# A change to a kernel

A Trainium2 kernel in raw Bass for eight cores. Each change is traced through the code before it is run; then its result is given, and at the end why.

## The inputs

From the reference program:

~~~python
kernel_name = 'mk_conv_preact_d4_conv_nhwc256_r4_4f69e1'
~~~

The reference program's inputs, by name, type and shape, before any split over the cores:

~~~text
x: float32 [2, 64, 64, 64]
L0_conv_kernel: float32 [3, 3, 2, 32, 64]
L0_conv_bias: float32 [64]
L1_conv_W: float32 [64, 64]
L2_conv_W: float32 [64, 64]
L3_conv_W_in: float32 [256, 64]
L3_conv_conv_w: float32 [128, 1, 4]
L3_conv_conv_b: float32 [128]
L3_conv_W_out: float32 [64, 128]
~~~

## The kernel

This version passes the check below. Parts that the changes do not touch are left out, as marked.

~~~python
from contextlib import ExitStack
import concourse.bass as bass
from concourse import mybir
F32 = mybir.dt.float32
F16 = mybir.dt.float16
U32 = mybir.dt.uint32
ALU = mybir.AluOpType
ACT = mybir.ActivationFunctionType
CORES = 8
B, IMG, C = 2, 64, 64
SHARES = CORES // B
T = IMG * IMG
HALVES = 2
HC = HALVES * C
HT = T // HALVES
HROWS = IMG // HALVES
QT = T // SHARES
SEAMS = SHARES
CTX = C // 2
LAYERS = 2
BANK = 512
CHUNKS = HT // BANK
TILES = T // 128
HTILES = HT // 128
DI = 128
TAPS = 4
GN_EPS = 1e-5
SIM_EPS = 1e-12
XN_SCALE = 256.0
P_SCALE = 2.0 ** 14
RELU_SCALE = P_SCALE ** 0.5 / XN_SCALE ** 2
T_SCALE = 16.0
EXPONENT = 0x7F800000
STEP_TILES = 4
GROUPS = T // BANK
PCOLS = STEP_TILES * BANK
COLUMNS = 2
def blocks_in_order():
    order = []
    for g in range(0, GROUPS, COLUMNS):
        own = range(g, g + COLUMNS)
        inner = [(a, q) for a in own for q in own if q <= a]
        if g:
            inner.sort(key=lambda block: block[0] == block[1])
        order += inner + [(a, q) for a in range(g + COLUMNS, GROUPS) for q in own]
    return order
BLOCKS = blocks_in_order()
STEPS = len(BLOCKS)
TURNED = [step for step, (a, g) in enumerate(BLOCKS) if a != g]
AHEAD = 2
TURN_LAG = 2
R_SLOTS, P_SLOTS, H_SLOTS, TURN_SLOTS = 2, 3, 3, 4
PAIRS = (0, 2)
Y_BANKS, Z_BANKS = (4, 5), (6, 7)
PARTIALS = [(g, a) for g in range(0, GROUPS, COLUMNS) for a in range(g + COLUMNS, GROUPS)]
def is_turned(step):
    return 0 <= step < STEPS and BLOCKS[step][0] != BLOCKS[step][1]
def turned_before(step):
    return sum(k < step for k in TURNED)
def partial_of(step):
    a, g = BLOCKS[step]
    first = g - g % COLUMNS
    return PARTIALS.index((first, a)) if a >= first + COLUMNS else None
def sum_order():
    order = []
    for step in range(STEPS + TURN_LAG):
        if is_turned(step - TURN_LAG):
            a, g = BLOCKS[step - TURN_LAG]
            n = partial_of(step - TURN_LAG)
            order.append(("turned", step - TURN_LAG, ("y", a) if n is None else ("z", n)))
        if step < STEPS:
            order.append(("direct", step, ("y", BLOCKS[step][1])))
    return order
SUMS = sum_order()
FIRST_SUM = {to: (kind, step) for kind, step, to in reversed(SUMS)}
LAST_SUM = {to: (kind, step) for kind, step, to in SUMS}
def emptied_after(to):
    kind, step = LAST_SUM[to]
    return min(step + (TURN_LAG if kind == "turned" else 0) + 1, STEPS - 1)
CROSSED = 2
NORMED = (slice(0, BANK), slice(BANK, 2 * BANK), slice(2 * BANK, HT))
SPREAD_BANKS = (4, 5)
VBATCH = 4
VALUE_BATCHES = HTILES // VBATCH
ROWS = BANK // IMG
LEAD = TAPS
STRIP_ROWS = HROWS + 2
TAP_ROWS = {0: 0, 2: CTX, 1: 2 * CTX}
CENTRE_ROW = 3 * CTX
NORM_PACK = 4
LAST_ROW = (HTILES // NORM_PACK - 1) * HALVES
CONST_WIDTHS = (128, HC, 128, LAST_ROW + 32, SEAMS)
START_WARM = 13
WARM_PRODUCTS = ((0, 11), (10, 3), (6, 8), (10, 12))
OWN = 4
PIECE = QT // OWN
def half_of(h):
    return slice(h * C, (h + 1) * C)
def chunk(n):
    return slice(n * BANK, (n + 1) * BANK)
def own_piece(n):
    return slice(n * PIECE, (n + 1) * PIECE)
def strip_part(n):
    return 0 if n == 0 else n * ROWS + 2, (n + 1) * ROWS + 2
STRIP_INNER = slice(1, IMG - 1)
STRIP_EDGES = (
    (slice(TAP_ROWS[0], TAP_ROWS[0] + CTX), slice(IMG - 1, IMG)),
    (slice(TAP_ROWS[2], TAP_ROWS[2] + CTX), slice(0, 1)),
    (slice(TAP_ROWS[1], CENTRE_ROW + CTX), slice(0, IMG, IMG - 1)),
)
class Chain:
    def __init__(self, eng, sem):
        self.eng, self.sem, self.n = eng, sem, 0
    def link(self, ins):
        self.n += 1
        ins.then_inc(self.sem, 1)
        self.eng.wait_ge(self.sem, self.n)
def build(nc, x, x_strips, constants, conv_k, conv_b, w1, w2, w_in, dw_w, dw_b, w_out, out):
    with ExitStack() as ctx:
        def sb(name, shape, dt=F32):
            return ctx.enter_context(nc.sbuf_tensor(name, shape, dt))
        def sem(name):
            return ctx.enter_context(nc.semaphore(name))
        X = sb("X", [HC, HT])
        Xn = sb("Xn", [HC, HT])
        Hn, Hsq = sb("Hn", [HC, HT]), sb("Hsq", [HC, HT])
        XS = sb("XS", [128, T], F16)
        XR = sb("XR", [128, T], F16)
        TS = sb("TS", [128, HALVES, HTILES, 2 * C], F16)
        consts = sb("consts", [128, sum(CONST_WIDTHS)])
        starts = [sum(CONST_WIDTHS[:i]) for i in range(len(CONST_WIDTHS))]
        ident, quad_mean, strip_mean, tile_rows, mask = (
            consts[:, a:a + n] for a, n in zip(starts, CONST_WIDTHS))
        ones = sb("ones", [128, 128])
        conv_w = sb("conv_w", [128, 3, C])
        conv_seam = sb("conv_seam", [128, 2, SEAMS, C])
        conv_bias = sb("conv_bias", [HC, 1])
        w_diag = sb("w_diag", [HC, LAYERS, HC])
        w_sq = sb("w_sq", [HC, LAYERS, HC])
        w_pow = sb("w_pow", [HC, LAYERS, HC])
        w_scaled = sb("w_scaled", [HC, LAYERS, HC])
        y_unscale = sb("y_unscale", [HC, LAYERS])
        w_in_nat = sb("w_in_nat", [DI, 2, C])
        w_out_nat = sb("w_out_nat", [C, DI])
        dw = sb("dw", [DI, TAPS])
        dw_bias = sb("dw_bias", [DI, 1])
        w_taps_nat = sb("w_taps_nat", [DI, TAPS, C])
        w_taps = sb("w_taps", [128, 2, DI])
        gate_abs = sb("gate_abs", [DI, C])
        gate_max = sb("gate_max", [DI, 1])
        gate_pow = sb("gate_pow", [DI, 1])
        gate_inv = sb("gate_inv", [DI, 1])
        gate_unscale = sb("gate_unscale", [DI, 1])
        gate_nat = sb("gate_nat", [DI, C])
        gate_t = sb("gate_t", [C, DI])
        gate_hi = sb("gate_hi", [2 * C, DI], F16)
        gate_lo = sb("gate_lo", [2 * C, DI], F16)
        w_outT = sb("w_outT", [DI, C])
        bn = sb("bn", [HC, CHUNKS, 6])
        mv = sb("mv", [HC, 2])
        gmean = sb("gmean", [HC, 1])
        dev2 = sb("dev2", [HC, 1])
        eps, unread = sb("eps", [HC, 1]), sb("unread", [HC, 1])
        gvar = sb("gvar", [HC, 1])
        gstd = sb("gstd", [HC, 1])
        rstd0 = sb("rstd0", [HC, 1])
        newton = sb("newton", [HC, 1])
        rhalf = sb("rhalf", [HC, 1])
        mhalf = sb("mhalf", [HC, 1])
        rstd = sb("rstd", [HC, 1])
        nshift = sb("nshift", [HC, 1])
        row_of = sb("row_of", [128, HTILES, HC])
        n2, nrm, nrt, inv = (sb(n, [128, 128]) for n in ("n2", "nrm", "nrt", "inv"))
        TW = sb("TW", [128, HALVES, HTILES, C])
        Rr = [sb(f"R{i}", [128, PCOLS])[:] for i in range(R_SLOTS)]
        Th = [sb(f"Th{i}", [128, PCOLS], F16)[:] for i in range(TURN_SLOTS)]
        Tl = [sb(f"Tl{i}", [128, PCOLS], F16)[:] for i in range(TURN_SLOTS)]
        Pp = [sb(f"P{i}", [128, PCOLS])[:] for i in range(P_SLOTS)]
        Ph = [sb(f"Ph{i}", [128, PCOLS], F16)[:] for i in range(H_SLOTS)]
        Pl = [sb(f"Pl{i}", [128, PCOLS], F16)[:] for i in range(H_SLOTS)]
        strips = sb("strips", [128, HALVES, STRIP_ROWS, IMG])
        strip = [strips[:, h] for h in range(HALVES)]
        seq = sb("seq", [2 * C, LEAD + QT])
        before = sb("before", [HC, TAPS - 1])
        Hs = sb("Hs", [2 * C, QT], F16)
        Su = [Xn[:, own_piece(n)] for n in range(OWN)]
        Sz = [Xn[:, own_piece(OWN + n)] for n in range(OWN)]
        Yg = [Hsq[:, own_piece(n)] for n in range(OWN)]
        PS = ctx.enter_context(nc.psum_tensor("PS", [128, 8, BANK], F32))
        def value_sums(v):
            return PS[:, v, :].rearrange("p (k h d) -> p h k d", h=HALVES, d=C)
        consts_loaded, conv_w_loaded, sim_w_loaded, ssm_w_loaded = (
            sem(n) for n in ("consts_loaded", "conv_w_loaded", "sim_w_loaded", "ssm_w_loaded"))
        x_loaded = [sem(f"x_loaded{n}") for n in range(CHUNKS)]
        strip_loaded = [sem(f"strip_loaded{n}") for n in range(CHUNKS)]
        row_of_zeroed, rows_of_ready = sem("row_of_zeroed"), sem("rows_of_ready")
        ones_ready, zeros_ready, seam_w_ready = sem("ones_ready"), sem("zeros_ready"), sem("seam_w_ready")
        dve_step, epi_step = sem("dve_step"), sem("epi_step")
        wsq_ready, wnorm_ready, wstd_in, wstd_ready, wscaled_ready = (
            sem(n) for n in ("wsq_ready", "wnorm_ready", "wstd_in", "wstd_ready", "wscaled_ready"))
        wgate_ready, gate_lo_ready = sem("wgate_ready"), sem("gate_lo_ready")
        wtaps_ready, wtapsT_ready, w_last_ready = sem("wtaps_ready"), sem("wtapsT_ready"), sem("w_last_ready")
        stats_ready, gmean_ready, dev2_ready, gvar_ready, std_ready, norm_ready = (
            sem(n) for n in ("stats_ready", "gmean_ready", "dev2_ready", "gvar_ready", "std_ready", "norm_ready"))
        strip_dve_ready, strip_act_ready, conv_ready, x_updated = (
            sem(n) for n in ("strip_dve_ready", "strip_act_ready", "conv_ready", "x_updated"))
        h_ready, hsq_ready, hsq_last_ready, n2_ready, n2max_ready, nrm_ready, inv_ready = (
            sem(n) for n in ("h_ready", "hsq_ready", "hsq_last_ready", "n2_ready", "n2max_ready", "nrm_ready", "inv_ready"))
        bc_ready, xn_ready = sem("bc_ready"), sem("xn_ready")
# ... lines 210 to 213 left out
        t_ready, thi_ready, tlo_ready = sem("t_ready"), sem("thi_ready"), sem("tlo_ready")
        s_ready, relu_done, sq_done, ph_done, pl_ready, pv_done, turned_used, x_added, y_used, z_used, tw_ready = (
            sem(n) for n in ("s_ready", "relu_done", "sq_done", "ph_done", "pl_ready", "pv_done", "turned_used", "x_added",
                             "y_used", "z_used", "tw_ready"))
        turned = [sem(f"turned{i}") for i in range(TURN_SLOTS)]
        def nth_turned(layer, step):
            return layer * len(TURNED) + turned_before(step)
        def wait_turned(eng, n):
            eng.wait_ge(turned[n % TURN_SLOTS], 32 * (n // TURN_SLOTS + 1))
        def wait_weights_used(eng, layer, step):
            if is_turned(step):
                eng.wait_ge(pl_ready, nth_turned(layer, step) + 1)
            else:
                eng.wait_ge(pv_done, layer * STEPS + step + 1)
        def wait_summed(eng, layer, to):
            kind, step = LAST_SUM[to]
            if kind == "turned":
                eng.wait_ge(turned_used, nth_turned(layer, step) + 1)
            else:
                eng.wait_ge(pv_done, layer * STEPS + step + 1)
        before_normed, before_ready, seq_first_ready, seq_second_ready, h_hi_ready, h_lo_ready = (
            sem(n) for n in ("before_normed", "before_ready", "seq_first_ready", "seq_second_ready", "h_hi_ready",
# ... lines 236 to 238 left out
        ZEROS = 5
        CONV_LOADS = 7
        block = ctx.enter_context(nc.Block())
        @block.sync
        def _(sp):
# ... lines 244 to 268 left out
            for layer in range(LAYERS):
# ... lines 270 to 275 left out
                for step in TURNED:
                    n = nth_turned(layer, step)
                    slot = n % TURN_SLOTS
                    if n >= TURN_SLOTS:
                        sp.wait_ge(turned_used, n - TURN_SLOTS + 1)
                    for part_ready, part, to in ((ph_done, Ph, Th), (pl_ready, Pl, Tl)):
                        sp.wait_ge(part_ready, n + 1)
                        sp.dma_start_transpose(to[slot].rearrange("p (k r) -> p k r", r=128),
                                               part[n % H_SLOTS]).then_inc(turned[slot], 16)
            for n in range(OWN):
                sp.wait_ge(x_final, n + 1)
# ... lines 287 to 327 left out
        def _(act):
            def group_std(done):
                act.wait_ge(gmean_ready, done)
                nc.scalar.activation(dev2[:], PS[:, 6, 0:1], ACT.Square, bias=mv[:, 0:1], scale=-1.0).then_inc(dev2_ready, 1)
                act.wait_ge(gvar_ready, done)
                nc.scalar.activation(gstd[:], PS[:, 4, 0:1], ACT.Sqrt, bias=eps[:]).then_inc(std_ready, 1)
# ... lines 334 to 344 left out
            for layer in range(LAYERS):
# ... lines 346 to 369 left out
                def relu(step):
                    at = layer * STEPS + step
                    if at >= R_SLOTS:
                        act.wait_ge(sq_done, at - R_SLOTS + 1)
                    for e in range(2):
                        bank = PAIRS[(at * 2 + e) % len(PAIRS)]
                        act.wait_ge(s_ready, at * 2 + e + 1)
                        nc.scalar.activation(Rr[at % R_SLOTS][:, e * 2 * BANK:(e + 1) * 2 * BANK],
                                             PS[:, bank:bank + 2, :].rearrange("p z n -> p (z n)"),
                                             ACT.Relu, scale=RELU_SCALE).then_inc(relu_done, 1)
                def square(step):
                    at = layer * STEPS + step
                    act.wait_ge(relu_done, at * 2 + 2)
                    if at >= P_SLOTS:
                        wait_weights_used(act, *divmod(at - P_SLOTS, STEPS))
                    nc.scalar.activation(Pp[at % P_SLOTS], Rr[at % R_SLOTS], ACT.Square).then_inc(sq_done, 1)
                relu(0)
                for step in range(STEPS):
                    if step + 1 < STEPS:
                        relu(step + 1)
                    square(step)
# ... lines 391 to 403 left out
        def _(dve):
# ... lines 405 to 414 left out
            def group_norm(done, mean_column=0):
                nc.vector.bn_aggr(mv[:], bn[:].rearrange("p n s -> p (n s)")).then_inc(stats_ready, 1)
                dve.wait_ge(dev2_ready, done)
                nc.vector.tensor_copy(gmean[:], PS[:, 6, mean_column:mean_column + 1])
                dve.wait_ge(std_ready, done)
                nc.vector.reciprocal(rstd0[:], gstd[:])
                link(nc.vector.tensor_scalar(gvar[:], PS[:, 4, 0:1], GN_EPS, None, ALU.add))
                nc.vector.scalar_tensor_tensor(out=newton[:], in0=rstd0[:], scalar=rstd0[:, 0:1], in1=gvar[:],
                                               op0=ALU.mult, op1=ALU.mult)
                nc.vector.tensor_scalar(rhalf[:], rstd0[:], -0.5, None, ALU.mult)
                link(nc.vector.scalar_tensor_tensor(out=mhalf[:], in0=gmean[:], scalar=0.5, in1=rstd0[:],
                                                    op0=ALU.mult, op1=ALU.mult))
                nc.vector.scalar_tensor_tensor(out=rstd[:], in0=newton[:], scalar=-3.0, in1=rhalf[:],
                                               op0=ALU.add, op1=ALU.mult)
                nc.vector.scalar_tensor_tensor(out=nshift[:], in0=newton[:], scalar=-3.0, in1=mhalf[:],
                                               op0=ALU.add, op1=ALU.mult).then_inc(norm_ready, 1)
            def normalised(out_, in_, rows):
                return nc.vector.tensor_scalar(out_, in_, gmean[rows, 0:1], rstd[rows, 0:1], ALU.subtract, ALU.mult)
            group_norm(1, mean_column=1)
            dve.wait_ge(norm_ready, 1)
# ... lines 435 to 443 left out
            def scale_value_weights():
                flat = "p l n -> p (l n)"
                dve.wait_ge(wnorm_ready, 1)
                nc.vector.tensor_scalar(w_pow[:].rearrange(flat), PS[:, 4, 0:LAYERS * HC], 1e-30, None,
                                        ALU.max).then_inc(wstd_in, 1)
                dve.wait_ge(wstd_ready, 1)
                bits = w_pow[:].rearrange(flat).bitcast(U32)
                link(nc.vector.tensor_scalar(bits, bits, EXPONENT, None, ALU.bitwise_and))
                mirrored = w_sq[:].rearrange(flat).bitcast(U32)
                link(nc.vector.tensor_scalar(mirrored, bits, EXPONENT, None, ALU.bitwise_xor))
                nc.vector.scalar_tensor_tensor(out=w_scaled[:], in0=w_diag[:], scalar=T_SCALE / 2, in1=w_sq[:],
                                               op0=ALU.mult, op1=ALU.mult).then_inc(wscaled_ready, 1)
            def output_scales():
                dve.wait_ge(wscaled_ready, 1)
                for l in range(LAYERS):
                    ins = nc.vector.scalar_tensor_tensor(out=w_sq[:, l, :], in0=w_pow[:, l, :],
                                                         scalar=1.0 / (T_SCALE * P_SCALE), in1=ident,
                                                         op0=ALU.mult, op1=ALU.mult)
                link(ins)
                link(nc.vector.tensor_reduce(out=y_unscale[:], in_=w_sq[:], axis=mybir.AxisListType.X, op=ALU.add))
            def last_weights():
                dve.wait_ge(ssm_w_loaded, 16 * 4)
                for i in range(TAPS):
                    ins = nc.vector.tensor_scalar(w_taps_nat[:, i, :], w_in_nat[:, 0, :], dw[:, TAPS - 1 - i:TAPS - i], None,
                                                  ALU.mult)
                ins.then_inc(wtaps_ready, 1)
                gate = w_in_nat[:, 1, :]
                link(nc.vector.scalar_tensor_tensor(out=gate_abs[:], in0=gate, scalar=-1.0, in1=gate, op0=ALU.mult,
                                                    op1=ALU.max))
                link(nc.vector.tensor_reduce(out=gate_max[:], in_=gate_abs[:], axis=mybir.AxisListType.X, op=ALU.max))
                link(nc.vector.tensor_scalar(gate_pow[:], gate_max[:], 1e-30, None, ALU.max))
                bits = gate_pow[:].bitcast(U32)
                link(nc.vector.tensor_scalar(bits, bits, EXPONENT, None, ALU.bitwise_and))
                link(nc.vector.reciprocal(gate_inv[:], gate_pow[:]))
                nc.vector.tensor_scalar(gate_unscale[:], gate_pow[:], 1.0 / (T_SCALE * XN_SCALE), None, ALU.mult)
                nc.vector.tensor_scalar(gate_nat[:], gate, gate_inv[:, 0:1], T_SCALE, ALU.mult, ALU.mult).then_inc(
                    wgate_ready, 1)
            def split_gate():
                dve.wait_ge(w_last_ready, 1)
                for half in (half_of(0), half_of(1)):
                    nc.vector.tensor_tensor(gate_lo[half, :], gate_t[:], gate_hi[0:C, :], ALU.subtract).then_inc(
                        gate_lo_ready, 1)
            dve.wait_ge(conv_w_loaded, 16 * CONV_LOADS)
            for n in range(CHUNKS):
                dve.wait_ge(conv_ready, n + 1)
                nc.vector.scalar_tensor_tensor(out=X[:, chunk(n)], in0=PS[:, n, :], scalar=conv_bias[:, 0:1],
                                               in1=X[:, chunk(n)], op0=ALU.add, op1=ALU.add).then_inc(x_updated, 1)
                dve.wait_ge(x_updated, n + 1)
                ins = nc.vector.bn_stats(bn[:, n, :], X[:, chunk(n)])
                if n == 0:
                    scale_value_weights()
            link(ins)
            added = 0
            for layer in range(LAYERS):
                group_norm(layer + 2)
                dve.wait_ge(norm_ready, layer + 2)
                for cols in NORMED:
                    normalised(Hn[:, cols], X[:, cols], slice(0, HC)).then_inc(h_ready, 1)
                dve.wait_ge(h_ready, (layer + 1) * len(NORMED))
                last = chunk(CHUNKS - 1)
                nc.vector.tensor_tensor(Hsq[:, last], Hn[:, last], Hn[:, last], ALU.mult).then_inc(hsq_last_ready, 1)
                dve.wait_ge(n2_ready, layer + 1)
                nc.vector.tensor_scalar(n2[:], PS[:, 7, 0:128], SIM_EPS, None, ALU.max).then_inc(n2max_ready, 1)
                dve.wait_ge(nrm_ready, layer + 1)
                link(nc.vector.reciprocal(nrm[:], nrm[:]))
                link(nc.vector.scalar_tensor_tensor(out=nrt[:], in0=nrm[:], scalar=-0.5 * XN_SCALE, in1=nrm[:],
                                                    op0=ALU.mult, op1=ALU.mult))
                link(nc.vector.tensor_tensor(nrt[:], nrt[:], n2[:], ALU.mult))
                nc.vector.scalar_tensor_tensor(out=inv[:], in0=nrt[:], scalar=1.5 * XN_SCALE, in1=nrm[:],
                                               op0=ALU.add, op1=ALU.mult).then_inc(inv_ready, 1)
                def value_parts(half):
                    dve.wait_ge(tw_ready, (layer + 1) * VALUE_BATCHES)
                    nc.vector.tensor_copy(TS[:, half, :, 0:C], TW[:, half]).then_inc(thi_ready, 1)
                    dve.wait_ge(thi_ready, layer * HALVES + half + 1)
                    nc.vector.tensor_tensor(TS[:, half, :, C:2 * C], TW[:, half], TS[:, half, :, 0:C],
                                            ALU.subtract).then_inc(tlo_ready, 1)
                def unit_vectors(i):
                    dve.wait_ge(bc_ready, layer * CHUNKS + i + 1)
                    cols = chunk(i)
                    nc.vector.tensor_tensor(Xn[:, cols], PS[:, SPREAD_BANKS[i % 2], :], Hn[:, cols], ALU.mult).then_inc(
                        xn_ready, 1)
                def unit_vectors_lo(i):
                    rows, cols = half_of(0), chunk(i)
                    dve.wait_ge(hi_ready[0], layer * CHUNKS + i + 1)
                    nc.vector.tensor_tensor(XR[rows, cols], Xn[rows, cols], XS[rows, cols], ALU.subtract).then_inc(
                        lo_ready[0], 1)
                    dve.wait_ge(lo_ready[0], layer * CHUNKS + i + 1)
                    nc.vector.tensor_copy(XS[C:HC, cols], XR[rows, cols]).then_inc(lo_crossed, 1)
                for i in range(CROSSED):
                    unit_vectors(i)
                for i in range(CROSSED):
                    unit_vectors_lo(i)
                for i in range(CROSSED, CHUNKS):
                    unit_vectors(i)
                    rows, cols = half_of(0), chunk(i)
                    dve.wait_ge(xn_ready, layer * CHUNKS + i + 1)
                    nc.vector.tensor_copy(XS[rows, cols], Xn[rows, cols]).then_inc(hi_ready[0], 1)
                    dve.wait_ge(hi_ready[0], layer * CHUNKS + i + 1)
                    nc.vector.tensor_copy(XR[C:HC, cols], XS[rows, cols])
                    unit_vectors_lo(i)
                def part_hi(step):
                    at, n = layer * STEPS + step, nth_turned(layer, step)
                    dve.wait_ge(sq_done, at + 1)
                    if n >= H_SLOTS:
                        before_layer, before_n = divmod(n - H_SLOTS, len(TURNED))
                        dve.wait_ge(pv_done, before_layer * STEPS + TURNED[before_n] + 1)
                        wait_turned(dve, n - H_SLOTS)
                    nc.vector.tensor_copy(Ph[n % H_SLOTS], Pp[at % P_SLOTS]).then_inc(ph_done, 1)
                def part_lo(step):
                    at, n = layer * STEPS + step, nth_turned(layer, step)
                    dve.wait_ge(ph_done, n + 1)
                    nc.vector.tensor_tensor(Pl[n % H_SLOTS], Pp[at % P_SLOTS], Ph[n % H_SLOTS],
                                            ALU.subtract).then_inc(pl_ready, 1)
                def add_to_image(group, bank, freed, part):
                    nonlocal added
                    rows, cols = half_of(group // CHUNKS), chunk(group % CHUNKS)
                    dve.wait_ge(x_added, added)
                    ins = nc.vector.scalar_tensor_tensor(
                        out=X[rows, cols], in0=PS[part * C:(part + 1) * C, bank, :],
                        scalar=y_unscale[rows, layer:layer + 1], in1=X[rows, cols], op0=ALU.mult, op1=ALU.add)
                    ins.then_inc(x_added, 1)
                    added += 1
                    if part:
                        dve.wait_ge(x_added, added)
                        dve.sem_inc(freed, 1)
                def add_sums(group):
                    wait_summed(dve, layer, ("y", group))
                    for part in range(2):
                        add_to_image(group, Y_BANKS[group % len(Y_BANKS)], y_used, part)
                def add_partial(n):
                    wait_summed(dve, layer, ("z", n))
                    for part in range(2):
                        add_to_image(PARTIALS[n][1], Z_BANKS[n % len(Z_BANKS)], z_used, part)
                def statistics(n):
                    return nc.vector.bn_stats(bn[:, n, :], X[:, chunk(n)])
                for step in range(STEPS):
                    if is_turned(step):
                        part_hi(step)
                        part_lo(step)
                    if step == 0:
                        value_parts(0)
                    if step == 4:
                        value_parts(1)
                    if (layer, step) == (0, 6):
                        output_scales()
                    if (layer, step) == (0, 16):
                        last_weights()
                    if (layer, step) == (1, 6):
                        split_gate()
                    for n in range(len(PARTIALS)):
                        if emptied_after(("z", n)) == step:
                            add_partial(n)
                    for group in range(GROUPS):
                        if emptied_after(("y", group)) == step:
                            add_sums(group)
                            if group >= CHUNKS:
                                dve.wait_ge(x_added, added)
                                ins = statistics(group - CHUNKS)
                link(ins)
            group_norm(LAYERS + 2)
            dve.wait_ge(norm_ready, LAYERS + 2)
            own = half_of(0)
            for n in range(OWN):
                at = LEAD - 1 + n * PIECE
                normalised(seq[0:C, at:at + PIECE], X[own, own_piece(n)], own).then_inc(seq_first_ready, 1)
            for n in range(OWN):
                tokens = seq[0:C, LEAD - 1 + n * PIECE:LEAD - 1 + (n + 1) * PIECE]
                dve.wait_ge(seq_first_ready, n + 1)
                nc.vector.tensor_scalar(Hs[0:C, own_piece(n)], tokens, XN_SCALE, None, ALU.mult).then_inc(h_hi_ready, 1)
                dve.wait_ge(h_hi_ready, n + 1)
                nc.vector.scalar_tensor_tensor(out=Hs[C:2 * C, own_piece(n)], in0=tokens, scalar=XN_SCALE,
                                               in1=Hs[0:C, own_piece(n)], op0=ALU.mult, op1=ALU.subtract).then_inc(
                    h_lo_ready, 1)
            def into_image(n):
                dve.wait_ge(o_ready, n + 1)
                nc.vector.tensor_tensor(X[own, own_piece(n)], PS[0:C, 4 + n, 0:PIECE], X[own, own_piece(n)],
                                        ALU.add).then_inc(x_final, 1)
            for n in range(OWN):
                dve.wait_ge(silu_done, n + 1)
                nc.vector.scalar_tensor_tensor(out=Yg[n], in0=Su[n], scalar=4.0, in1=Sz[n],
                                               op0=ALU.mult, op1=ALU.mult).then_inc(gated_ready, 1)
                if n >= 1:
                    into_image(n - 1)
            into_image(OWN - 1)
        @block.tensor
        def _(pe):
            mm = nc.tensor.matmul
            def keep_warm(products):
                for _ in range(products):
                    mm(PS[:, 7, 0:128], ones[:], ones[:], start=True, stop=True)
            def group_means(done, means=quad_mean):
                keep_warm(WARM_PRODUCTS[done - 1][0])
                pe.wait_ge(stats_ready, done)
                ins = mm(PS[:, 6, 0:1], quad_mean, mv[:, 0:1], start=True, stop=True)
                if means is not quad_mean:
                    ins = mm(PS[:, 6, 1:2], means, mv[:, 0:1], start=True, stop=True)
                ins.then_inc(gmean_ready, 1)
                mm(PS[:, 4, 0:1], means, mv[:, 1:2], start=True, stop=False)
                pe.wait_ge(dev2_ready, done)
                mm(PS[:, 4, 0:1], means, dev2[:], start=False, stop=True).then_inc(gvar_ready, 1)
                keep_warm(WARM_PRODUCTS[done - 1][1])
            pe.wait_ge(ones_ready, 1)
            keep_warm(START_WARM)
            pe.wait_ge(consts_loaded, 16)
            group_means(1, strip_mean)
            pe.wait_ge(conv_w_loaded, 16 * CONV_LOADS)
            pe.wait_ge(zeros_ready, ZEROS)
            for n in range(CHUNKS):
                pe.wait_ge(strip_dve_ready, n + 1)
                pe.wait_ge(strip_act_ready, n + 1)
                seam_above = n % 2 == 0
                seam_ky, full_ky = (0, 2) if seam_above else (2, 0)
                beside = slice(0, IMG) if seam_above else slice(BANK - IMG, BANK)
                rest = slice(IMG, BANK) if seam_above else slice(0, BANK - IMG)
                def operand(h, ky, cols):
                    first = n * ROWS + ky + cols.start // IMG
                    return strip[h][:, first:first + (cols.stop - cols.start) // IMG, :].rearrange("p r w -> p (r w)")
                for h in range(HALVES):
                    mm(PS[half_of(h), n, :], conv_w[:, 1, :], operand(h, 1, slice(0, BANK)), start=True, stop=False)
                for h in range(HALVES):
                    mm(PS[half_of(h), n, rest], conv_w[:, seam_ky, :], operand(h, seam_ky, rest), start=False, stop=False)
                pe.wait_ge(seam_w_ready, 2 * SEAMS)
                for h in range(HALVES):
                    seam = (h * CHUNKS + n + 1) // 2 % SEAMS
                    mm(PS[half_of(h), n, beside], conv_seam[:, 0 if seam_above else 1, seam, :],
                       operand(h, seam_ky, beside), start=False, stop=False)
                for h in range(HALVES):
                    ins = mm(PS[half_of(h), n, :], conv_w[:, full_ky, :], operand(h, full_ky, slice(0, BANK)), start=False,
                             stop=True)
                ins.then_inc(conv_ready, 1)
                if n == 0:
                    pe.wait_ge(wsq_ready, 1)
                    mm(PS[:, 4, 0:LAYERS * HC], ones[:], w_sq[:].rearrange("p l n -> p (l n)"), start=True,
                       stop=True).then_inc(wnorm_ready, 1)
            def transpose_last_weights():
                pe.wait_ge(wtaps_ready, 1)
                for s in range(2):
                    nc.tensor.transpose(PS[:, 3, s * DI:(s + 1) * DI],
                                        w_taps_nat[:, 2 * s:2 * s + 2, :].rearrange("d t c -> d (t c)"), ident)
                pe.wait_ge(wgate_ready, 1)
                nc.tensor.transpose(PS[0:C, 3, 2 * DI:3 * DI], gate_nat[:], ident)
                nc.tensor.transpose(PS[:, 3, 3 * DI:3 * DI + C], w_out_nat[:], ident[0:C, 0:C]).then_inc(
                    wtapsT_ready, 1)
            for layer in range(LAYERS):
                if layer == 1:
                    transpose_last_weights()
                group_means(layer + 2)
                def values(v):
                    for i in range(VBATCH):
                        k = v * VBATCH + i
                        ins = mm(PS[:, v, i * HC:(i + 1) * HC],
                                 Hn[:, k * 128:(k + 1) * 128], w_scaled[:, layer, :], start=True, stop=True)
                    ins.then_inc(t_ready, 1)
                def spread(i):
                    if i >= 2:
                        pe.wait_ge(xn_ready, layer * CHUNKS + i - 1)
                    for k in range(STEP_TILES):
                        ins = mm(PS[:, SPREAD_BANKS[i % 2], k * 128:(k + 1) * 128], row_of[:, i * STEP_TILES + k, :], inv[:],
                                 start=True, stop=True)
                    ins.then_inc(bc_ready, 1)
                if layer == 0:
                    pe.wait_ge(rows_of_ready, HTILES // NORM_PACK)
                if layer == 0:
                    pe.wait_ge(wscaled_ready, 1)
                pe.wait_ge(h_ready, layer * len(NORMED) + 1)
                values(0)
                for n in range(CHUNKS):
                    if n < CHUNKS - 1:
                        pe.wait_ge(hsq_ready, layer * (CHUNKS - 1) + n + 1)
                    else:
                        pe.wait_ge(hsq_last_ready, layer + 1)
                    for k in range(n * HTILES // CHUNKS, (n + 1) * HTILES // CHUNKS):
                        at = LAST_ROW - k // NORM_PACK * HALVES
                        rows = slice(k % NORM_PACK * 32, (k % NORM_PACK + 1) * 32)
                        ins = mm(PS[rows, 7, 0:128], tile_rows[:, at:at + 32], Hsq[:, k * 128:(k + 1) * 128],
                                 start=(k < NORM_PACK), stop=(k >= HTILES - NORM_PACK))
                ins.then_inc(n2_ready, 1)
                pe.wait_ge(h_ready, (layer + 1) * len(NORMED))
                for v in range(1, VALUE_BATCHES):
                    if layer == 1 and v == VALUE_BATCHES - 1:
                        pe.wait_ge(w_last_ready, 1)
                    values(v)
                pe.wait_ge(inv_ready, layer + 1)
                for i in range(CHUNKS):
                    spread(i)
                def similarities(step):
                    a, g = BLOCKS[step]
                    queries, at = chunk(g), layer * STEPS + step
                    if a >= CHUNKS:
                        pe.wait_ge(moved1[a - CHUNKS], (layer + 1) * 32)
                    else:
                        if a < CROSSED:
                            pe.wait_ge(hi_crossed, layer * CROSSED + a + 1)
                        pe.wait_ge(lo_crossed, layer * CHUNKS + a + 1)
                    for jj in range(STEP_TILES):
                        pair = at * 2 + jj // 2
                        bank = PAIRS[pair % len(PAIRS)] + jj % 2
                        if jj % 2 == 0 and step * 2 + jj // 2 >= len(PAIRS):
                            pe.wait_ge(relu_done, pair - len(PAIRS) + 1)
                        if step == 0:
                            pe.wait_ge(tw_ready, layer * VALUE_BATCHES + jj + 1)
# ... lines 745 to 748 left out
                        if jj % 2 == 1:
                            ins.then_inc(s_ready, 1)
                def values_of(group, tile):
                    return divmod(group * STEP_TILES + tile, HTILES)
                def wait_bank(kind, step, to):
                    if FIRST_SUM[to] != (kind, step):
                        return
                    if to[0] == "z":
                        n = layer * len(PARTIALS) + to[1]
                        if n >= len(Z_BANKS):
                            pe.wait_ge(z_used, n - len(Z_BANKS) + 1)
                    else:
                        n = layer * GROUPS + to[1]
                        if n >= len(Y_BANKS):
                            pe.wait_ge(y_used, n - len(Y_BANKS) + 1)
                def weighted_sums(step):
                    a, g = BLOCKS[step]
                    n, to = nth_turned(layer, step), ("y", g)
                    pe.wait_ge(pl_ready, n + 1)
                    pe.wait_ge(tlo_ready, layer * HALVES + a // CHUNKS + 1)
                    wait_bank("direct", step, to)
                    first, last = FIRST_SUM[to] == ("direct", step), LAST_SUM[to] == ("direct", step)
                    for jj in range(STEP_TILES):
                        half, tile = values_of(a, jj)
                        for part in (Ph, Pl):
                            ins = mm(PS[:, Y_BANKS[g % len(Y_BANKS)], :], TS[:, half, tile, :],
                                     part[n % H_SLOTS][:, jj * BANK:(jj + 1) * BANK],
                                     start=(first and jj == 0 and part is Ph),
                                     stop=(last and jj == STEP_TILES - 1 and part is Pl))
                    ins.then_inc(pv_done, 1)
                def whole_weighted_sums(step):
                    a, g = BLOCKS[step]
                    at, to = layer * STEPS + step, ("y", g)
                    pe.wait_ge(sq_done, at + 1)
                    if step == 0:
                        pe.wait_ge(xn_ready, (layer + 1) * CHUNKS)
                    wait_bank("direct", step, to)
                    first, last = FIRST_SUM[to] == ("direct", step), LAST_SUM[to] == ("direct", step)
                    for jj in range(STEP_TILES):
                        half, tile = values_of(a, jj)
                        ins = mm(PS[half_of(jj % 2), Y_BANKS[g % len(Y_BANKS)], :], TW[:, half, tile, :],
                                 Pp[at % P_SLOTS][:, jj * BANK:(jj + 1) * BANK], start=(first and jj < 2),
                                 stop=(last and jj >= STEP_TILES - 2))
                    ins.then_inc(pv_done, 1)
                def turned_sums(step):
                    a, g = BLOCKS[step]
                    n, partial = nth_turned(layer, step), partial_of(step)
                    to = ("y", a) if partial is None else ("z", partial)
                    bank = Y_BANKS[a % len(Y_BANKS)] if partial is None else Z_BANKS[partial % len(Z_BANKS)]
                    wait_turned(pe, n)
                    wait_bank("turned", step, to)
                    first, last = FIRST_SUM[to] == ("turned", step), LAST_SUM[to] == ("turned", step)
                    for b in range(STEP_TILES):
                        half, tile = values_of(g, b)
                        for part in (Th, Tl):
                            keys = part[n % TURN_SLOTS].rearrange("p (j b r) -> p b j r", j=STEP_TILES, r=128)[:, b]
                            ins = mm(PS[:, bank, :].rearrange("p (j r) -> p j r", r=128), TS[:, half, tile, :], keys,
                                     start=(first and b == 0 and part is Th),
                                     stop=(last and b == STEP_TILES - 1 and part is Tl))
                    ins.then_inc(turned_used, 1)
                for step in range(STEPS + TURN_LAG):
                    for similar in range(0 if step == 0 else step + AHEAD, min(step + AHEAD + 1, STEPS)):
                        similarities(similar)
                    if is_turned(step - TURN_LAG):
                        turned_sums(step - TURN_LAG)
                    if step < STEPS:
                        if is_turned(step):
                            weighted_sums(step)
                        else:
                            whole_weighted_sums(step)
                pe.wait_ge(z_used, (layer + 1) * len(PARTIALS))
            group_means(LAYERS + 2)
            pe.wait_ge(w_last_ready, 1)
            pe.wait_ge(gate_lo_ready, 2)
            pe.wait_ge(before_ready, 2)
            def out_product(n):
                pe.wait_ge(gated_ready, n + 1)
                mm(PS[0:C, 4 + n, 0:PIECE], w_outT[:], Yg[n], start=True, stop=True).then_inc(o_ready, 1)
# ... lines 827 to 840 left out
_WEIGHTS = ['L0_conv_kernel', 'L0_conv_bias', 'L1_conv_W', 'L2_conv_W', 'L3_conv_W_in', 'L3_conv_conv_w',
            'L3_conv_conv_b', 'L3_conv_W_out']
def kernel(**inputs):
# ... lines 844 to 849 left out
    weights = {f"in_{name}_dram": _np.ascontiguousarray(inputs[name]) for name in _WEIGHTS}
    group_of = _np.arange(HC) % C // 2
    strip_group = _np.concatenate([_np.arange(CTX)] * 3 + [_np.arange(CTX, C)]) // 2
    fixed = [_np.eye(128, dtype=x.dtype)]
    fixed += [((group_of[:, None] == to[None, :]) / 4).astype(x.dtype) for to in (group_of, strip_group)]
    fixed += [(_np.arange(HC)[:, None] // C + LAST_ROW == _np.arange(LAST_ROW + 32)[None, :]).astype(x.dtype)]
    cores = []
    for core in range(CORES):
        b, q = divmod(core, SHARES)
        turned = _np.roll(x[b], -q * turn, axis=0)
        rows = turned.reshape(HALVES, HT, C).transpose(0, 2, 1).reshape(HC, HT)
        strips = _np.zeros((128, HALVES, STRIP_ROWS, IMG), dtype=x.dtype)
        for h in range(HALVES):
            near = _np.take(turned, range(h * HROWS - 1, (h + 1) * HROWS + 1), axis=0, mode="wrap").transpose(2, 0, 1)
            strips[TAP_ROWS[0]:TAP_ROWS[0] + CTX, h, :, 1:] = near[:CTX, :, :-1]
            strips[TAP_ROWS[1]:TAP_ROWS[1] + CTX, h] = near[:CTX]
# ... lines 866 to 868 left out
        seams[:, (SHARES - q) % SHARES] = 0.0
        cores.append({"in_x_dram": _np.ascontiguousarray(rows), "in_strips_dram": strips,
                      "in_constants_dram": _np.concatenate(fixed + [seams], axis=1), **weights})
    nc = _bacc.Bacc("TRN2", target_bir_lowering=False, num_devices=CORES)
    args = [nc.dram_tensor(name, a.shape, _mybir.dt.from_np(a.dtype), kind="ExternalInput").ap()
            for name, a in cores[0].items()]
    args.append(nc.dram_tensor("out_0_dram", (C, QT), _mybir.dt.float32, kind="ExternalOutput").ap())
    build(nc, *args)
    r = _run(nc, cores, core_ids=list(range(CORES)))
    quarters = _np.stack([r.results[core]["out_0_dram"] for core in range(CORES)])
    return _np.ascontiguousarray(quarters.transpose(0, 2, 1)).reshape(x.shape)
~~~

## The check

Each version is built for the chip and then run in the instruction-level simulator with its race detector on. The run must end, and the outputs must be finite and agree with the reference within bounds. A version can fail by a data race, a semaphore race, a deadlock, NaN or inf, wrong values, a read of memory that it has not written, or a refusal by the build. The simulator fills memory that was never written with NaN and refuses most reads of bytes that still belong to an earlier tile.

## Change 1, to the kernel above

~~~diff
--- before.py
+++ after.py
@@ -34,7 +34,7 @@
 STEP_TILES = 4
 GROUPS = T // BANK
 PCOLS = STEP_TILES * BANK
-COLUMNS = 2
+COLUMNS = 1
 def blocks_in_order():
     order = []
     for g in range(0, GROUPS, COLUMNS):
@@ -50,8 +50,8 @@
 AHEAD = 2
 TURN_LAG = 2
 R_SLOTS, P_SLOTS, H_SLOTS, TURN_SLOTS = 2, 3, 3, 4
-PAIRS = (0, 2)
-Y_BANKS, Z_BANKS = (4, 5), (6, 7)
+PAIRS = (0, 2, 6)
+Y_BANKS, Z_BANKS = (4,), (5,)
 PARTIALS = [(g, a) for g in range(0, GROUPS, COLUMNS) for a in range(g + COLUMNS, GROUPS)]
 def is_turned(step):
     return 0 <= step < STEPS and BLOCKS[step][0] != BLOCKS[step][1]
@@ -74,9 +74,10 @@
 SUMS = sum_order()
 FIRST_SUM = {to: (kind, step) for kind, step, to in reversed(SUMS)}
 LAST_SUM = {to: (kind, step) for kind, step, to in SUMS}
-def emptied_after(to):
-    kind, step = LAST_SUM[to]
-    return min(step + (TURN_LAG if kind == "turned" else 0) + 1, STEPS - 1)
+EMPTIED = [[] for _ in range(STEPS)]
+for kind, step, to in SUMS:
+    if LAST_SUM[to] == (kind, step):
+        EMPTIED[min(step + (TURN_LAG if kind == "turned" else 0) + 1, STEPS - 1)].append(to)
 CROSSED = 2
 NORMED = (slice(0, BANK), slice(BANK, 2 * BANK), slice(2 * BANK, HT))
 SPREAD_BANKS = (4, 5)
@@ -584,21 +585,20 @@
                         value_parts(0)
                     if step == 4:
                         value_parts(1)
-                    if (layer, step) == (0, 6):
+                    if (layer, step) == (0, 1):
                         output_scales()
                     if (layer, step) == (0, 16):
                         last_weights()
                     if (layer, step) == (1, 6):
                         split_gate()
-                    for n in range(len(PARTIALS)):
-                        if emptied_after(("z", n)) == step:
+                    for kind, n in EMPTIED[step]:
+                        if kind == "z":
                             add_partial(n)
-                    for group in range(GROUPS):
-                        if emptied_after(("y", group)) == step:
-                            add_sums(group)
-                            if group >= CHUNKS:
-                                dve.wait_ge(x_added, added)
-                                ins = statistics(group - CHUNKS)
+                        else:
+                            add_sums(n)
+                        if kind == "y" and n >= CHUNKS:
+                            dve.wait_ge(x_added, added)
+                            ins = statistics(n - CHUNKS)
                 link(ins)
             group_norm(LAYERS + 2)
             dve.wait_ge(norm_ready, LAYERS + 2)
~~~

### Trace

**Step 1. The diff in order.**
- Hunk 1: `COLUMNS` goes from 2 to 1. This alters `BLOCKS`, `TURNED`, `PARTIALS`, `partial_of`.
- Hunk 2: `PAIRS = (0, 2, 6)` puts similarities in banks 0-3, 6, 7. `Y_BANKS = (4,)` and `Z_BANKS = (5,)` leave one bank each.
- Hunk 3: `emptied_after` becomes `EMPTIED`, a list per step filled in `SUMS` order.
- Hunk 4: `output_scales()` moves from step 6 to step 1 of layer 0. It touches `w_sq`, `y_unscale`.
- Hunk 5: the DVE drain follows `EMPTIED[step]`, no longer all z and then all y. It touches `X`, `bn`, `y_used`, `z_used`.

**Step 2. The block order.** GROUPS = 8, CHUNKS = 4. Each g gives (g,g), then (g+1,g) to (7,g). Diagonals fall on steps 0, 8, 15, 21, 26, 30, 33, 35. STEPS = 36, with 28 turned. The tail is 30 (5,5), 31 (6,5), 32 (7,5), 33 (6,6), 34 (7,6), 35 (7,7). Every turned block has a >= g+1, so each goes to its own z, and `PARTIALS` has 28 entries in block order. y g receives only direct sums, first at its diagonal and last at (7,g): steps 7, 14, 20, 25, 29, 32, 34, 35.

**Step 3. Accumulation flags.** y's first sum is `whole_weighted_sums`, with `start=(first and jj < 2)` on partition halves 0-63 and 64-127. Those are different quadrants, so neither start clears the other's bits. Later `weighted_sums` accumulate with start false. y7 opens and closes within step 35. Each z starts at b == 0 with Th. Y and Z banks are distinct, so no other group's start clears them.

**Step 4. Do banks 6 and 7 collide with earlier users?** Bank 7 holds the n2 product, and DVE reads it before `inv_ready`, which PE awaits. Bank 6 holds group means, read by ACT before `dev2_ready` and by DVE before `h_ready`; PE awaits both. In layer 0, pairs 0 and 1 use banks 0-3 and pair 2 uses 6, 7 with no relu wait (2 < 3). Pair 3 waits relu_done >= 1. Layer 1 starts at pair 72, 72 % 3 = 0, so banks 0-3 again meet `tw_ready`. Pair 74 takes bank 6 with no wait; its previous similarity reader was relu of pair 71. PE passed `pe.wait_ge(sq_done, at + 1)` for step 35, which follows that relu. The same wait covers `keep_warm` writing bank 7 before `stats_ready`. No conflict.

**Step 5. Banks 4 and 5.** `spread` uses them, and step 0 waits `xn_ready` for all four chunks before y0. z0 comes later on PE. At layer 1, y waits y_used >= 8 and z waits z_used >= 28. Ordered.

**Step 6. Can one bank each deadlock?**
- First trips: turned(1) runs at PE step 3 and z0 is drained at DVE step 4. turned(2) at PE step 4 waits z_used >= 1. DVE step 4 first needs sq_done of step 4, whose similarities were issued at PE step 2. It progresses.
- Middle: diagonal 8 waits y_used >= 1. y0 is in `EMPTIED[8]`, after z of block 5. PE had turned(5) at step 7 and direct(7) at step 7. It progresses.
- `similarities(10)` at PE step 8 needs relu up to the first half of step 9, hence sq_done of step 7. That square needs `pl_ready` of step 4. It progresses.
- Tail: `EMPTIED[35]` collects, in `SUMS` order, turned 32 (z26), direct 34 (y6), direct 35 (y7), turned 34 (z27). PE runs turned(32), direct(34), direct(35) waiting y_used >= 7, then turned(34) waiting z_used >= 27. DVE frees z26 and y6 first, so both waits are met. No deadlock.

**Step 7. Transposed slots.** part_hi for n waits pv_done and turned for n-3. SP for n-3 waits turned_used >= n-6, which PE issues earlier. `TURN_SLOTS = 4` and a lag of 2 still fit.

**Step 8. Moved `output_scales`.** The first `y_unscale` read is z0 at step 4. The writer at step 1 is followed by `link`. `w_sq` was read by PE before `wnorm_ready`, and the multiply reading it is awaited through `wscaled_ready`. Its inputs exist by then. This closes.

**Step 9. TS readiness.** Block (4,0) is step 4, and DVE runs `value_parts(1)` at step 4 before its drains. PE waits `tlo_ready`. Turned blocks with g >= 4 come much later. Good.

**Step 10. Does each statistic see a finished X?** `statistics(n - CHUNKS)` runs after `add_sums(n)` and reads both halves of the chunk.
- Group 4: its last partial is block (4,3), step 22, drained at 25; y4 is at 30. Complete.
- Group 5: block (5,4), step 27, drained at 30; y5 at 33. Complete.
- Group 6: block (6,5), step 31, drained at 34; y6 at 35. Complete.
- Group 7: block (7,6), step 34, is z27, and PARTIALS[27] = (6, 7). By Step 6, y7 precedes z27. DVE runs `add_sums(7)`, then `ins = statistics(3)`, then `add_partial(27)`, which adds into `X[rows, cols]` of group 7.

So `bn[:, 3, :]` for half 1 lacks the values of key group 6 for 512 tokens. Nothing recomputes it: `link(ins)` only waits, and `group_norm` aggregates `bn` as it stands. The removed code drained all z before any y at one step, so this did not arise.

**Step 11. Is the error large enough?** X itself is complete, since `add_partial(27)` ends with a wait on `x_added`. Only mean and variance are stale, in both layers. The missing piece is one of eight key groups for one eighth of the tokens. Weights relu(sim)^2 pick keys aligned with the query, so the 512 contributions add coherently and the update can rival or exceed X. Then group 7's variance is low by up to about a quarter, the total by up to a few percent and rstd is off by about one percent. The Newton step and fp16 hi/lo splits suggest bounds tighter than that. With very small weights it could shrink; the weight distribution is not visible.

**Step 12. Race aspect.** The bn_stats read of X and the later write are both on DVE. The Trainium skill's PSUM page on engine and sequencer instructions calls VectorE's queue strict FIFO, and the write follows the read, so this is a stale read by program order, not a race.

**Step 13. Left-out lines.** The matmuls inside `similarities`, parts of ACT and SP, and parts of `kernel` are not printed; nothing is concluded from them.

**Step 14. Weighing.** Banks, semaphores and slot waits all close. The certain fault on every schedule is statistics(3) taken before z27 is added. The run should end with finite outputs normalised by wrong statistics. The forecast is wrong values; the remaining doubt is the size of the error against the bounds.

Verdict before the run: it gives wrong values (chance of passing: 8 in 100).

### Result

The version failed with a data race.

~~~text
RaceCondition: Single-core race (core 0)
WRITE(X) without proper synchronization with prior op READ(X) which is DVE instruction #228, but this WRITE is only synchronized with DVE instructions through #227.
Prior Instruction I-1708 : DVE BNStats wait:S[x_added]>=70 out=[dt.float32@bn_set+18:[[24, 128], [1, 6]]] in=[dt.float32@X_set+1536:[[2048, 128], [1, 512]]]  update:S[dve_step]++1
Current Instruction I-1711 : DVE TensorScalarPtr wait:S[x_added]>=70 out=[dt.float32@X_set+132608:[[2048, 64], [1, 512]]] in=[dt.float32@PS_set+2560:[[4096, 64], [1, 512]], dt.float32@y_unscale_set+128:[[2, 64], [1, 1]], dt.float32@X_set+132608:[[2048, 64], [1, 512]]] op0=AluOpType.mult reverse0=False op1=AluOpType.add reverse1=False apply_transpose=False is_tensor_scalar_addr=False is_scalar_tensor_tensor=True is_tensor_tensor_scan=False negate_second_output=False  update:S[x_added]++1
~~~

## Trying a fix

Step 10 found this order: `statistics(3)` is the BNStats read, DVE #228, and z27's first `add_to_image` is the WRITE; both wait only for `x_added` 70. Statistics must follow every drain of the step, with y7 kept before z27, since `turned_sums(34)` is issued after block 35's sums.

~~~diff
--- before.py
+++ after.py
@@ -597,4 +597,5 @@
                         else:
                             add_sums(n)
+                    for kind, n in EMPTIED[step]:
                         if kind == "y" and n >= CHUNKS:
                             dve.wait_ge(x_added, added)
~~~

At step 35 the drains stay z26, y6, y7, z27, so both bank waits are still met. Then `statistics(2)` and `statistics(3)` wait for `x_added` 72 in layer 0 and 144 in layer 1, and read a finished X. Earlier statistics have no later write to their chunks in the layer, and `link(ins)` covers the last one. The remaining risk is a fault in layer 1 or the tail that the race hid; the bank waits there were recounted and close. Chance of passing: 88 in 100.

The patched version passed the check.

The run confirms that statistics after the step's drains close the fault, in simulation (the patched version was not run on a chip). It is a cure: the statistics now include z27. `statistics(2)` gives up its place before y7; moving only `statistics(3)` would do by the code. Nor must y7 be kept before z27: block 35's sums wait only for y6 to be freed (`y_used` 7) and `turned_sums(34)` only for z26 (`z_used` 27), so by the code z27 could also be drained before y7. "both wait only for `x_added` 70" is false of z27's write: `wait_summed` first makes it wait for `turned_used`, which counts PE work.

## Why change 1 failed

The deciding rule comes from the message: a write after a read of the same bytes on one DVE queue needs a wait or an explicit drain that covers the read. The BNStats increments `dve_step`, whose wait, `link(ins)`, comes after the step loop. Before the change, `add_partial` ran for every z of a step before any y, so no write of that chunk followed its statistics before `link(ins)`.

The Trainium skill's PSUM page calls VectorE's queue strict FIFO, so the reported order may itself be harmless. A chip would still normalise with statistics that lack z27, by program order. The size of that error is not run.

The trace in hindsight. Step 12 went wrong. It had the exact pair, `statistics(3)` and then z27's write, and closed it as "a stale read by program order, not a race". It assumed that queue order satisfies the race detector.

The printed code shows otherwise. `Chain.link` makes the DVE wait for its own increment, and `add_to_image` has `dve.wait_ge(x_added, added)` before its write. Setting z27's only wait on a DVE increment, `x_added` 70, which y7's last add makes before the BNStats is issued, beside the BNStats's own increment of `dve_step`, which is waited for only after the step loop, would have shown the gap.

Step 14 repeated the error by letting all semaphores close and ranking only wrong values. Step 10's order and its drain steps recount correctly. Step 11's size estimate remains not run.

To carry over. When a change reorders a read and a later write of one buffer on the same DVE queue, check that a wait or an explicit drain before the write covers the read, a wait through the read's own increment or that of a later compute instruction on that queue. Queue order alone does not satisfy this check.
